# A change to a kernel

A Trainium2 kernel in raw Bass. Each change is traced through the code before it is run; then its result is given, and at the end why.

## The inputs

From the reference program:

~~~python
kernel_name = 'mk_gnn_preln_d1_gnn_r8_425aab'
_drawn_inputs = setup_inputs
def setup_inputs(seed: int=0):
    np.random.seed(seed)
    _w = jnp.asarray
    def _rec_inputs():
        import jax
        import jax.numpy as jnp
        _gk = jax.random.key(seed)
        x = -0.000202 + 1 * jax.random.normal(jax.random.fold_in(_gk, 1), (12500, 128), jnp.float32)
        _s = jax.random.randint(jax.random.fold_in(_gk, 2), (100000,), 0, 12500, jnp.int32)
        _d = jax.random.randint(jax.random.fold_in(_gk, 3), (100000,), 0, 12500, jnp.int32)
        _loop = jnp.arange(12500, dtype=jnp.int32)
        src = jnp.concatenate([_s, _d, _loop])
        dst = jnp.concatenate([_d, _s, _loop])
        _o = jnp.argsort(dst, stable=True)
        src = src[_o]
        dst = dst[_o]
        edge_attr_16 = 0.000254156 + 0.999948 * jax.random.normal(jax.random.fold_in(_gk, 11), (212500, 16), jnp.float32)
        return (x, src, dst, edge_attr_16)
    x, src, dst, edge_attr_16 = _rec_inputs()
    def _L0_gnn_setup():
        import jax, jax.numpy as jnp
        import numpy as np
        N, E = (6250, 100000)
        D, ED, L = (128, 16, 3)
        key = jax.random.key(seed)
        ks = jax.random.split(key, 16)
        inp = {'x': jax.random.normal(ks[0], (N, D), jnp.float32), 'edge_index': jax.random.randint(ks[1], (2, E), 0, N, jnp.int64), 'edge_attr': jax.random.normal(ks[2], (E, ED), jnp.float32), 'enc_w': jax.random.normal(ks[3], (D, D), jnp.float32) / np.sqrt(D), 'enc_b': jnp.zeros((D,), jnp.float32), 'edge_w': jax.random.normal(ks[4], (L, ED, D), jnp.float32) / np.sqrt(ED), 'edge_b': jnp.zeros((L, D), jnp.float32), 'mlp_w1': jax.random.normal(ks[5], (L, D, 2 * D), jnp.float32) / np.sqrt(D), 'mlp_b1': jnp.zeros((L, 2 * D), jnp.float32), 'mlp_w2': jax.random.normal(ks[6], (L, 2 * D, D), jnp.float32) / np.sqrt(2 * D), 'mlp_b2': jnp.zeros((L, D), jnp.float32), 'eps': jnp.zeros((L,), jnp.float32), 'out_w': jax.random.normal(ks[7], (D * (L + 1), D), jnp.float32) / np.sqrt(D * (L + 1)), 'out_b': jnp.zeros((D,), jnp.float32)}
        return inp
    _L0_gnn_all = _L0_gnn_setup()
    _L0_gnn_in = {k: v for k, v in _L0_gnn_all.items() if k in ('enc_w', 'enc_b', 'edge_w', 'edge_b', 'mlp_w1', 'mlp_b1', 'mlp_w2', 'mlp_b2', 'eps', 'out_w', 'out_b')}
    del _L0_gnn_all
    return {'x': x, 'src': src, 'dst': dst, 'edge_attr_16': edge_attr_16, 'L0_gnn_enc_w': _L0_gnn_in['enc_w'], 'L0_gnn_enc_b': _L0_gnn_in['enc_b'], 'L0_gnn_edge_w': _L0_gnn_in['edge_w'], 'L0_gnn_edge_b': _L0_gnn_in['edge_b'], 'L0_gnn_mlp_w1': _L0_gnn_in['mlp_w1'], 'L0_gnn_mlp_b1': _L0_gnn_in['mlp_b1'], 'L0_gnn_mlp_w2': _L0_gnn_in['mlp_w2'], 'L0_gnn_mlp_b2': _L0_gnn_in['mlp_b2'], 'L0_gnn_eps': _L0_gnn_in['eps'], 'L0_gnn_out_w': _L0_gnn_in['out_w'], 'L0_gnn_out_b': _L0_gnn_in['out_b']}
def setup_inputs(seed=0):
    import zlib
    import numpy as np
    out = dict(_drawn_inputs(seed))
    spreads = {'L0_gnn_enc_b': (0.0, 0.1),
     'L0_gnn_edge_b': (0.0, 0.1),
     'L0_gnn_mlp_b1': (0.0, 0.1),
     'L0_gnn_mlp_b2': (0.0, 0.1),
     'L0_gnn_eps': (0.0, 0.1),
     'L0_gnn_out_b': (0.0, 0.1)}
    factors = {}
    for name, (base, spread) in spreads.items():
        noise = np.random.default_rng([zlib.crc32(name.encode()), seed]).standard_normal(out[name].shape)
        drawn = base * np.exp(spread * noise) if base else spread * noise
        out[name] = jnp.asarray(drawn.astype(out[name].dtype))
    for name, factor in factors.items():
        out[name] = (out[name] * factor).astype(out[name].dtype)
    return out
~~~

## The kernel

This version passes the check below. Parts that the changes do not touch are left out, as marked.

~~~python
import concourse.bass as bass
from concourse import mybir
from contextlib import ExitStack
P = 128
D = 128
KE = 16
WIN = 64
TG = 4
HB = 8
RING = 16
UT = 4
UC = UT * P
XP = 20
NE_PS = 3
NA_PS = 2
NHOT = 4
S0 = 32
N0 = 4
def gnn_kernel(nc, x_t, src_t, dst_t, dst_g, ea_t, enc_w, enc_b, edge_w, edge_b, w1, b1, w2, b2,
               eps, out_w, out_b, out, edges):
    f32, i32 = mybir.dt.float32, mybir.dt.int32
    ALU, ACT, AX = mybir.AluOpType, mybir.ActivationFunctionType, mybir.AxisListType
    NT = x_t.shape[1] // D
    NP = NT * P
    NI = NT // UT
    NTE = src_t.shape[1]
    NG = NTE // TG
    NB = NG // HB
    NBODY = NG // RING
    SPARE = NTE - -(-edges // P)
    L = w1.shape[0]
    HC = w1.shape[2] // D
    GR = 4
    KA = TG * KE + 1
    NPARTS = NT // XP
    assert NT % XP == 0 and XP % UT == 0 and NG % (2 * RING) == 0 and NG <= P * GR and HC == 2 and NI > 8
    assert SPARE < RING * TG and NI <= NB
    h_table = [nc.dram_tensor(f"h_table{u}", (NP, D), f32).ap() for u in range(2)]
    h_rows = [h.rearrange("(t p) d -> p t d", p=P) for h in h_table]
    spans_dram = nc.dram_tensor("spans", (2, NG), i32).ap()
    ctx = ExitStack()
    with ctx:
        def sb(name, shape, dt=f32):
            return ctx.enter_context(nc.sbuf_tensor(name, shape, dt))
        def sem(name):
            return ctx.enter_context(nc.semaphore(name))
        def sems(name, n):
            return [sem(f"{name}{i}") for i in range(n)]
        out_acc = sb("out_acc", [P, NT, D])
        agg_t = sb("agg_t", [P, NP + WIN])
        rows = sb("rows", [P, RING, TG, D])
# ... lines 52 to 57 left out
        spans_i = sb("spans_i", [NG // GR, 2, GR], i32)
        base_row = sb("base_row", [1, NG], i32)
        far_row = sb("far_row", [1, NG], i32)
        span_row = sb("span_row", [1, NG], i32)
        span_max = sb("span_max", [1, 1], i32)
        later_lo = [sb(f"later_lo{i}", [1, 2 * NB]) for i in range(2)]
        ends_i = sb("ends_i", [1, NI], i32)
        ends = sb("ends", [1, NI])
        block_i = sb("block_i", [1, NB], i32)
        block_f = sb("block_f", [1, NB])
# ... lines 68 to 71 left out
        iota_i = sb("iota_i", [P, WIN], i32)
        iota = sb("iota", [P, WIN])
        iota_far = sb("iota_far", [P, WIN])
        ident = sb("ident", [P, P])
        encw = sb("encw", [P, D])
        encb = sb("encb", [P, 1])
# ... lines 78 to 82 left out
        outw = sb("outw", [P, L + 1, D])
        outb = sb("outb", [P, D])
        eps1 = sb("eps1", [P, L + 1])
        lneps = sb("lneps", [P, 1])
        first_root = sb("first_root", [P, 1])
        mean = sb("mean", [P, NT])
        dif = sb("dif", [P, NT])
        var = sb("var", [P, NT])
        vs = sb("vs", [P, NT])
        std = sb("std", [P, NT])
        rstd = sb("rstd", [P, NT])
        nmr = sb("nmr", [P, NT])
        hid = sb("hid", [P, HC, UC])
        h_t = sb("h_t", [P, UC])
        h_n = sb("h_n", [P, UT, D])
        p_hn = [rows[:, u, :, :] for u in range(2)]
        p_turned = [rows[:, 2 + u, :, :].rearrange("p t d -> p (t d)") for u in range(2)]
        p_ht = [rows[:, 4 + u, :, :].rearrange("p t d -> p (t d)") for u in range(2)]
        p_rows = [rows[:, 6 + u, :, :] for u in range(2)]
        early = rows[:, 8:12, :, :].rearrange("p r t d -> p (r t d)")
        dst_n = early[0:NG // GR, :].bitcast(i32).rearrange("c (g e) -> c g e", g=GR)
        below = early[0:1, 0:NB * NI].rearrange("a (b i) -> a b i", i=NI)
        dst_i = rows[:, 12:16, :, :].rearrange("p r t d -> p (r t d)")[:, 0:NTE].bitcast(i32)
        hot_flat = onehot[:, :, :, :].rearrange("p r t w -> p (r t w)")
        base_all = hot_flat[:, 0:NG].bitcast(i32)
        stats = hot_flat[:, NG:NG + 6 * NT].rearrange("p (t s) -> p t s", s=6)
        bank = [ctx.enter_context(nc.psum_tensor(f"bank{i}", [P, 512], f32)) for i in range(8)]
        e_ps = bank[0:NE_PS]
        agg_ps = bank[NE_PS:NE_PS + NA_PS]
        iota_ps = bank[5][:, 0:WIN]
        zh_ps, zt_ps = bank[6], bank[7]
        turn_ps, enc_ps, back_ps = bank[0:2], bank[2:4], bank[4:6]
        s_par = sem("s_par")
        s_enc = sem("s_enc")
        s_edgew = sem("s_edgew")
# ... lines 118 to 120 left out
        s_span = sem("s_span")
        s_sp_out = sem("s_sp_out")
        s_sp_in = sem("s_sp_in")
# ... lines 124 to 128 left out
        s_stats = sem("s_stats")
        s_var = sem("s_var")
        s_std = sem("s_std")
        s_norm = sem("s_norm")
        p_norm_a = sem("p_norm_a")
        p_norm_g = sem("p_norm_g")
        p_turn = sem("p_turn")
        p_moved = sem("p_moved")
        p_enc = sem("p_enc")
        p_h = sem("p_h")
        p_kept = sem("p_kept")
        p_back = sem("p_back")
        p_copied = sem("p_copied")
        outb_added = sem("outb_added")
        o0_done = sem("o0_done")
        o0_added = sem("o0_added")
        seeded0 = sem("seeded0")
# ... lines 146 to 152 left out
        seeded = sem("seeded")
        o_added = sem("o_added")
        stored = sem("stored")
        p_stored = sems("p_stored", 2)
        s_w = sem("s_w")
        idx_in = sems("idx_in", 4)
        attr_in = sems("attr_in", 2)
        gathered = sems("gathered", RING)
        e_done = sem("e_done")
# ... lines 162 to 169 left out
        s_out = sem("s_out")
        s_passed = {eng.engine: sem(f"s_passed_{name}") for name, eng in (
            ("pool", nc.gpsimd), ("act", nc.scalar), ("pe", nc.tensor), ("dve", nc.vector))}
        N_PAR = 5
        N_CONST = 10
        block = ctx.enter_context(nc.Block())
        def take(eng, s, n):
            eng.wait_ge(s, n)
            eng.sem_clear(s)
        def wait_apart(eng, s, n):
            eng.wait_ge(s, n)
            eng.sem_inc(s_passed[eng.engine], 1)
        def load_extra(eng):
            eng.wait_ge(s_ready, 1)
            return eng.value_load(extra[0:1, 0:1], min_val=0, max_val=NP // WIN + 1)
        def far_passes(eng, n, one_pass, after=None):
            with eng.If(n > 0):
                with eng.Fori(0, n):
# ... lines 188 to 190 left out
        def load_unit(eng, hb):
            return eng.value_load(unit_at[0:1, bass.ds(hb, 1)], min_val=0, max_val=NI)
        def unit_before(unit):
            return nc.s_assert_within(unit - 1, 0, NI - 1, skip_runtime_bounds_check_because=(
                "the table holds 1 to NI or 0, and 0 is branched around"))
        def load_left(eng):
            return eng.value_load(unit_at[0:1, NB:NB + 1], min_val=0, max_val=NI)
        def nodes_left(eng, first, node_body):
            with eng.If(first < NI):
                with eng.Fori(first, NI) as i:
                    node_body(i)
        @block.sync
        def _(sp):
            def load_x(part):
                t = slice(part * XP, (part + 1) * XP)
                sp.dma_start(out_acc[:, t, :], x_t[:, t.start * D:t.stop * D].rearrange("p (t d) -> p t d", d=D))\
                  .then_inc(s_x[part], 16)
            for part in range(NPARTS):
                load_x(part)
                if part == 1:
                    sp.dma_start(dst_n, dst_g.rearrange("c (g e) -> c g e", g=GR)).then_inc(s_dst, 16)
            sp.dma_start(dst_i, dst_t).then_inc(s_dst_t, 16)
            sp.wait_ge(s_zeroed, 3)
            for j in range(TG):
                cols = slice(j * D, (j + 1) * D)
                sp.dma_start(edgew[j * KE:(j + 1) * KE, :, cols], edge_w.rearrange("l k n -> k l n"))\
                  .then_inc(s_edgew, 16)
                sp.dma_start(edgew[KA - 1:KA, :, cols], edge_b.rearrange("(a l) n -> a l n", a=1))\
                  .then_inc(s_edgew, 16)
            for i in range(NI):
                sp.wait_ge(p_copied, i + 1)
                sp.dma_start(h_rows[0][:, i * UT:(i + 1) * UT, :], p_rows[i % 2]).then_inc(p_stored[i % 2], 16)
            with sp.Fori(0, L) as l:
                def far_pass():
                    with sp.Fori(0, NG) as g:
                        take(sp, f_next, 1)
                        sp.dma_start(idx[0][:, 0:TG], src_t[:, bass.ds(g * TG, TG)]).then_inc(f_idx, 16)
                        sp.dma_start(attr[0][0:KA - 1, 0:P], ea_t[:, bass.ds(g * P, P)]).then_inc(f_attr, 16)
                with sp.Fori(0, NB // 4) as c:
                    for r in range(4):
                        b = c * 4 + r
                        m = l * NB + b
                        sp.wait_ge(summed, m * HB + (S0 - 3 * HB))
                        sp.dma_start(idx[r][:, :], src_t[:, bass.ds(b * (HB * TG), HB * TG)])\
                          .then_inc(idx_in[r], 16)
                        sp.wait_ge(e_done, m * HB + (S0 - HB))
                        sp.dma_start(attr[r % 2][0:KA - 1, :], ea_t[:, bass.ds(b * (HB * P), HB * P)])\
                          .then_inc(attr_in[r % 2], 16)
                far_passes(sp, load_extra(sp), far_pass)
            with sp.Fori(0, NI) as i:
                sp.wait_ge(o_added, i + ((L - 1) * NI + 1 + N0))
                sp.dma_start(out[:, bass.ds(i * (UT * D), UT * D)].rearrange("p (t d) -> p t d", d=D),
                             out_acc[:, bass.ds(i * UT, UT), :]).then_inc(s_out, 16)
            sp.wait_ge(s_out, 16 * NI)
        @block.gpsimd
        def _(g):
# ... lines 247 to 252 left out
            g.memset(lneps[:, :], 1e-5).then_inc(s_const, 1)
            g.memset(agg_t[:, NP:NP + WIN], 0.0).then_inc(s_const, 1)
            for i in range(2):
                g.memset(later_lo[i][:, NB:2 * NB], float(2 * NP)).then_inc(s_const, 1)
# ... lines 257 to 260 left out
            for i in range(2):
                g.memset(attr[i][:, :], 1.0).then_inc(s_zeroed, 1)
            for i in range(NI):
                if i % (XP // UT) == 0:
                    g.wait_ge(s_norm, i // (XP // UT) + 1)
                if i >= 2:
                    g.wait_ge(p_turn, i - 1)
                for j in range(1, UT):
                    t = i * UT + j
                    last = g.tensor_scalar(p_hn[i % 2][:, j, :], out_acc[:, t, :], rstd[:, t:t + 1], nmr[:, t:t + 1],
                                           ALU.mult, ALU.add)
                last.then_inc(p_norm_g, 1)
            def gather(l, dst, index):
                return g.indirect_dma_start(dst, None, h_table[l % 2], bass.IndirectOffsetOnAxis(ap=index, axis=0))
            for u in range(2):
                g.wait_ge(p_stored[u], (NI + 1 - u) // 2 * 16)
            for l in range(L):
                if l:
                    g.wait_ge(stored, l * NI * 16 + 16)
                def far_pass():
                    with g.Fori(0, NG):
                        take(g, f_idx, 16)
                        for j in range(TG):
                            gather(l, rows[:, 0, j, :], idx[0][:, j:j + 1]).then_inc(f_rows, 16)
                        g.wait_ge(f_rows, 16 * TG)
                        g.inc_swdge_sem([f_rows], [16 * TG], mode="sub")
                        g.sem_inc(f_got, 1)
# ... lines 288 to 300 left out
                                    g.inc_swdge_sem([gathered[slot]], [16], mode="add")
# ... lines 302 to 306 left out
        def _(act):
            for s in (hid_ready, h_ready):
                act.sem_inc(s, N0)
            act.dma_start(encw[:, :], enc_w).then_inc(s_enc, 16)
            act.dma_start(encb[:, :], enc_b).then_inc(s_enc, 16)
            act.dma_start(b1s[:, :], b1).then_inc(s_par, 16)
            act.dma_start(b2s[:, :], b2).then_inc(s_par, 16)
            act.dma_start(eps1[:, 0:L], eps.partition_broadcast(P)).then_inc(s_par, 16)
            act.dma_start(outw[:, :, :], out_w.rearrange("(l k) n -> k l n", k=D)).then_inc(s_par, 16)
            act.dma_start(outb[:, :], out_b.partition_broadcast(P)).then_inc(s_par, 16)
            act.wait_ge(s_const, N_CONST)
            nc.scalar.activation(first_root[:, :], lneps[:, :], ACT.Sqrt, bias=lneps[:, 0:1])
            def roots(part):
                t = slice(part * XP, (part + 1) * XP)
                act.wait_ge(s_var, part + 1)
                nc.scalar.activation(std[:, t], var[:, t], ACT.Sqrt, bias=lneps[:, 0:1]).then_inc(s_std, 1)
            def normalise(i):
                if i % (XP // UT) == 0:
                    act.wait_ge(s_norm, i // (XP // UT) + 1)
                if i >= 2:
                    act.wait_ge(p_turn, i - 1)
                for j in range(1):
                    t = i * UT + j
                    last = nc.scalar.activation(p_hn[i % 2][:, j, :], out_acc[:, t, :], ACT.Relu,
                                                bias=nmr[:, t:t + 1], scale=rstd[:, t:t + 1])
                last.then_inc(p_norm_a, 1)
            def take_h0(i):
                if i == 0:
                    act.wait_ge(s_enc, 32)
                act.wait_ge(p_enc, i + 1)
                if i >= 2:
                    act.wait_ge(p_back, i - 1)
                nc.scalar.activation(p_ht[i % 2], enc_ps[i % 2][:, :], ACT.Identity, bias=encb[:, 0:1])\
                  .then_inc(p_h, 1)
                nc.scalar.activation(agg_t[:, i * UC:(i + 1) * UC], enc_ps[i % 2][:, :], ACT.Identity,
                                     bias=encb[:, 0:1]).then_inc(p_kept, 1)
            roots(0)
            normalise(0)
            for i in range(NI):
                if i + 1 < NI:
                    normalise(i + 1)
                if i >= 1:
                    take_h0(i - 1)
                if i % (XP // UT) == 1 and i // (XP // UT) + 1 < NPARTS:
                    roots(i // (XP // UT) + 1)
            take_h0(NI - 1)
            act.wait_ge(s_span, 1)
            for i in range(2):
                act.dma_start(spans_dram[i, :].rearrange("(c g) -> c g", g=GR), spans_i[:, i, :])\
                   .then_inc(s_sp_out, 16)
            act.wait_ge(s_sp_out, 32)
            act.dma_start(base_row[:, :], spans_dram[0:1, :]).then_inc(s_sp_in, 16)
            act.dma_start(far_row[:, :], spans_dram[0:1, :]).then_inc(s_sp_in, 16)
            act.dma_start(span_row[:, :], spans_dram[1:2, :]).then_inc(s_sp_in, 16)
            act.dma_start(base_all, spans_dram[0, :].partition_broadcast(P)).then_inc(s_sp_in, 16)
            act.wait_ge(s_eps, 1)
            for i in range(NI):
                act.wait_ge(o0_done, i + 1)
                cols = agg_t[:, i * UC:(i + 1) * UC]
                nc.scalar.activation(cols, cols, ACT.Identity, scale=eps1[:, 0:1]).then_inc(seeded0, 1)
            def far_pass():
                with act.Fori(0, NG):
                    take(act, f_sum, 1)
                    nc.scalar.activation(rows[:, 0, :, :], rows[:, 0, :, :], ACT.Relu).then_inc(f_msg, 1)
            n_far = load_extra(act)
            def load_weights(l):
                act.dma_start(w1s[:, :], w1[l, :, :]).then_inc(s_w, 16)
                act.dma_start(w2s[:, :, :], w2[l, :, :].rearrange("(c p) n -> p c n", p=D))\
                   .then_inc(s_w, 16)
# ... lines 376 to 395 left out
                def node_body(i):
                    relu_z(i)
                    relu_h(i)
                    store(i)
# ... lines 400 to 414 left out
        def _(pe):
# ... lines 416 to 420 left out
            def turn(i):
                pe.wait_ge(p_norm_a, i + 1)
                pe.wait_ge(p_norm_g, i + 1)
                if i >= 2:
                    pe.wait_ge(p_moved, i - 1)
                for j in range(UT):
                    last = nc.tensor.transpose(turn_ps[i % 2][:, j * P:(j + 1) * P], p_hn[i % 2][:, j, :], ident[:, :])
                last.then_inc(p_turn, 1)
            def encode(i):
                if i == 0:
                    pe.wait_ge(s_enc, 32)
                pe.wait_ge(p_moved, i + 1)
                if i >= 2:
                    pe.wait_ge(p_kept, i - 1)
                nc.tensor.matmul(enc_ps[i % 2][:, :], encw[:, :], p_turned[i % 2], start=True, stop=True)\
                  .then_inc(p_enc, 1)
            def turn_back(i):
                pe.wait_ge(p_h, i + 1)
                if i >= 2:
                    pe.wait_ge(p_copied, i - 1)
                for j in range(UT):
                    last = nc.tensor.transpose(back_ps[i % 2][:, j * P:(j + 1) * P], p_ht[i % 2][:, j * P:(j + 1) * P],
                                               ident[:, :])
                last.then_inc(p_back, 1)
            turn(0)
            for i in range(NI):
                if i + 1 < NI:
                    turn(i + 1)
                encode(i)
                if i >= 1:
                    turn_back(i - 1)
            turn_back(NI - 1)
            for i in range(NI):
                if i == 0:
                    pe.wait_ge(s_par, 16 * N_PAR)
                    pe.wait_ge(p_kept, NI)
                    pe.wait_ge(p_copied, NI)
                if i >= 8:
                    pe.wait_ge(o0_added, i - 7)
                for j in range(UT):
                    cols = slice((i * UT + j) * P, (i * UT + j + 1) * P)
                    last = nc.tensor.matmul(bank[i % 8][:, j * D:(j + 1) * D], agg_t[:, cols], outw[:, 0, :],
                                            start=True, stop=True)
                last.then_inc(o0_done, 1)
            pe.wait_ge(o0_added, NI)
            pe.wait_ge(s_edgew, 32 * TG)
            def edge_terms(dst, cols, l):
                return nc.tensor.matmul(dst[:, :], cols, edgew[:, bass.ds(l, 1), :].rearrange("p a n -> p (a n)"),
                                        start=True, stop=True)
            def window_sums(dst, slot, hot_slot):
                for j in range(TG):
                    last = nc.tensor.matmul(dst[:, 0:WIN], rows[:, slot, j, :], onehot[:, hot_slot, j, :],
                                            start=(j == 0), stop=(j == TG - 1))
                return last
            n_far = load_extra(pe)
            with pe.Fori(0, L) as l:
                def far_pass():
                    with pe.Fori(0, NG):
                        take(pe, f_attr, 16)
                        edge_terms(e_ps[0], attr[0][:, 0:P], l).then_inc(f_e, 1)
                        take(pe, f_hot, 1)
                        take(pe, f_msg, 1)
                        window_sums(agg_ps[0], 0, 0).then_inc(f_agg, 1)
# ... lines 484 to 508 left out
                def node_body(i):
                    node_z(i)
                    node_h(i)
                    node_out(i)
# ... lines 513 to 549 left out
        def _(dve):
# ... lines 551 to 556 left out
            def own(ins):
                step[0] += 1
                ins.then_inc(s_step, 1)
                dve.wait_ge(s_step, step[0])
            dve.wait_ge(s_const, N_CONST)
            own(v.tensor_copy(iota[:, :], iota_i[:, :]))
            own(v.tensor_copy(iota_far[:, :], iota[:, :]))
            own(v.tensor_copy(ends[:, :], ends_i[:, :]))
            own(v.tensor_copy(block_f[:, :], block_i[:, :]))
            def tile_stats(part, first, n):
                if first == 0:
                    dve.wait_ge(s_x[part], 16)
                for t in range(part * XP + first, part * XP + first + n):
                    v.bn_stats(stats[:, t, :], out_acc[:, t, :]).then_inc(s_stats, 1)
            def variance(part):
                t = slice(part * XP, (part + 1) * XP)
                dve.wait_ge(s_stats, (part + 1) * XP)
                own(v.tensor_tensor(dif[:, t], stats[:, t, 1], stats[:, t, 4], ALU.subtract))
                own(v.tensor_tensor(dif[:, t], dif[:, t], dif[:, t], ALU.mult))
                own(v.tensor_tensor(vs[:, t], stats[:, t, 2], stats[:, t, 5], ALU.add))
                own(v.tensor_scalar(vs[:, t], vs[:, t], 1.0 / D, None, ALU.mult))
                v.scalar_tensor_tensor(out=var[:, t], in0=dif[:, t], scalar=0.25, in1=vs[:, t], op0=ALU.mult,
                                       op1=ALU.add).then_inc(s_var, 1)
                own(v.tensor_tensor(mean[:, t], stats[:, t, 1], stats[:, t, 4], ALU.add))
            def scale_and_shift(part):
                t = slice(part * XP, (part + 1) * XP)
                dve.wait_ge(s_std, part + 1)
                own(v.reciprocal(rstd[:, t], std[:, t]))
                v.scalar_tensor_tensor(out=nmr[:, t], in0=mean[:, t], scalar=-0.5, in1=rstd[:, t], op0=ALU.mult,
                                       op1=ALU.mult).then_inc(s_norm, 1)
            def move_turned(i):
                dve.wait_ge(p_turn, i + 1)
                if i >= 2:
                    dve.wait_ge(p_enc, i - 1)
                v.tensor_scalar(p_turned[i % 2], turn_ps[i % 2][:, :], 0.0, None, ALU.max).then_inc(p_moved, 1)
            def copy_rows(i):
                dve.wait_ge(p_back, i + 1)
                if i >= 2:
                    dve.wait_ge(p_stored[i % 2], i // 2 * 16)
                v.tensor_copy(p_rows[i % 2], back_ps[i % 2][:, :].rearrange("p (t d) -> p t d", d=D))\
                 .then_inc(p_copied, 1)
            def find_spans():
                dve.wait_ge(s_dst, 16)
                own(v.tensor_reduce(lo[:, 0, :], dst_n, AX.X, ALU.min))
                own(v.tensor_reduce(lo[:, 1, :], dst_n, AX.X, ALU.max))
                own(v.tensor_tensor(span[:, :], lo[:, 1, :], lo[:, 0, :], ALU.subtract))
                own(v.tensor_copy(spans_i[:, 0, :], lo[:, 0, :]))
                v.tensor_copy(spans_i[:, 1, :], span[:, :]).then_inc(s_span, 1)
            def find_units():
                dve.wait_ge(s_sp_in, 64)
                dve.wait_ge(s_dst_t, 16)
                own(v.tensor_reduce(span_max[:, :], span_row[:, :], AX.X, ALU.max))
# ... lines 609 to 640 left out
                                    dst_i.rearrange("p (g t) -> p g t", t=TG),
                                    base_all.unsqueeze(2).broadcast_to([P, NG, TG]), ALU.subtract))
                dve.sem_inc(s_ready, 1)
            U = XP // UT
            tile_stats(0, 0, XP)
            variance(0)
            scale_and_shift(0)
            move_turned(0)
            for i in range(NI):
                part, u = i // U, i % U
                if part + 1 < NPARTS and u < 2:
                    tile_stats(part + 1, u * (XP // 2), XP // 2)
                if i + 1 < NI:
                    move_turned(i + 1)
                if part + 1 < NPARTS and u == 1:
                    variance(part + 1)
                if i >= 1:
                    copy_rows(i - 1)
                if part + 1 < NPARTS and u == 2:
                    scale_and_shift(part + 1)
            copy_rows(NI - 1)
            find_spans()
            dve.wait_ge(s_par, 16 * N_PAR)
            own(v.tensor_scalar(eps1[:, :], eps1[:, :], 1.0, None, ALU.add))
            dve.sem_inc(s_eps, 1)
            for i in range(NI):
                if i == 8:
                    find_units()
                dve.wait_ge(o0_done, i + 1)
                acc = out_acc[:, i * UT:(i + 1) * UT, :]
                v.tensor_tensor(acc, bank[i % 8][:, :].rearrange("p (t d) -> p t d", d=D), acc, ALU.add)\
                 .then_inc(o0_added, 1)
                dve.wait_ge(o0_added, i + 1)
                v.tensor_tensor(acc, acc, outb[:, :].unsqueeze(1).broadcast_to([P, UT, D]), ALU.add)\
                 .then_inc(outb_added, 1)
            dve.wait_ge(outb_added, NI)
            def one_hot(slot, numbers, g):
                return v.tensor_tensor(onehot[:, slot, :, :], numbers.unsqueeze(1).broadcast_to([P, TG, WIN]),
                                       dst_rel[:, bass.ds(g * TG, TG)].unsqueeze(2).broadcast_to([P, TG, WIN]),
                                       ALU.is_equal)
            def load_base(table, g):
                return dve.value_load(table[0:1, bass.ds(g, 1)], min_val=0, max_val=NP)
            def add_window(base, ps):
                cols = agg_t[:, bass.ds(base, WIN)]
                return v.tensor_tensor(cols, ps[:, 0:WIN], cols, ALU.add)
            def add_terms(slot, ps):
                part = rows[:, slot, :, :]
                return v.tensor_tensor(part, ps[:, :].rearrange("p (t d) -> p t d", d=D), part, ALU.add)
            def far_pass():
                v.tensor_scalar(iota_far[:, :], iota_far[:, :], float(WIN), None, ALU.add).then_inc(f_shift, 1)
                v.tensor_scalar(far_row[:, :], far_row[:, :], float(WIN), float(NP), ALU.add, ALU.min)\
                 .then_inc(f_shift, 1)
                take(dve, f_shift, 2)
                with dve.Fori(0, NG) as g:
                    dve.sem_inc(f_next, 1)
                    one_hot(0, iota_far[:, :], g).then_inc(f_hot, 1)
                    take(dve, f_e, 1)
                    take(dve, f_got, 1)
                    add_terms(0, e_ps[0]).then_inc(f_sum, 1)
                    base = load_base(far_row, g)
                    take(dve, f_agg, 1)
                    add_window(base, agg_ps[0]).then_inc(f_add, 1)
                    take(dve, f_add, 1)
# ... lines 704 to 755 left out
    rows = -(-n // (P * tiles_up_to)) * P * tiles_up_to
# ... lines 757 to 759 left out
def kernel(x, src, dst, edge_attr_16, L0_gnn_enc_w, L0_gnn_enc_b, L0_gnn_edge_w, L0_gnn_edge_b, L0_gnn_mlp_w1,
# ... lines 761 to 790 left out
    args = {k: nc.dram_tensor(k, a.shape, mybir.dt.from_np(a.dtype), kind="ExternalInput").ap()
            for k, a in arrays.items()}
    args["out"] = nc.dram_tensor("out", arrays["x_t"].shape, mybir.dt.float32, kind="ExternalOutput").ap()
# ... lines 794 to 798 left out
~~~

## The check

Each version is built for the chip and then run in the instruction-level simulator with its race detector on. The run must end, and the outputs must be finite and agree with the reference within bounds. A version can fail by a data race, a semaphore race, a deadlock, NaN or inf, wrong values, a read of memory that it has not written, or a refusal by the build. The simulator fills memory that was never written with NaN and refuses most reads of bytes that still belong to an earlier tile. The race detector takes semaphore waits and drains, with what follows from them, as order. Queue order serves between TensorE's matmuls and transposes, except in the row-tile case below; on another engine it does not order a compute instruction's write after an earlier compute instruction's read, whatever the distance. It also counts as data races, when nothing orders them, two engines on one PSUM bank and 32-partition quadrant, reads included; two matmuls from different row tiles of one tiling mode into one bank and quadrant; and two Pool instructions in which different Q7 cores both read or both write the same 16 partitions, the cores being counted from each operand's start partition. A wait on an engine's compute instruction covers its earlier compute instructions. Most reads of SBUF or PSUM bytes last written under another tensor's name are refused, padding included.

## Change 1, to the kernel above

~~~diff
--- before.py
+++ after.py
@@ -11,6 +11,7 @@
 UT = 4
 UC = UT * P
 XP = 20
+FIRST = 8
 NE_PS = 3
 NA_PS = 2
 NHOT = 4
@@ -32,8 +33,9 @@
     HC = w1.shape[2] // D
     GR = 4
     KA = TG * KE + 1
-    NPARTS = NT // XP
-    assert NT % XP == 0 and XP % UT == 0 and NG % (2 * RING) == 0 and NG <= P * GR and HC == 2 and NI > 8
+    parts = [0, FIRST] + list(range(XP, NT + 1, XP))
+    NPARTS = len(parts) - 1
+    assert NT % XP == 0 and FIRST % UT == 0 and FIRST < XP and XP % UT == 0 and NG % (2 * RING) == 0 and NG <= P * GR and HC == 2 and NI > 8
     assert SPARE < RING * TG and NI <= NB
     h_table = [nc.dram_tensor(f"h_table{u}", (NP, D), f32).ap() for u in range(2)]
     h_rows = [h.rearrange("(t p) d -> p t d", p=P) for h in h_table]
@@ -83,6 +85,7 @@
         outw = sb("outw", [P, L + 1, D])
         outb = sb("outb", [P, D])
         eps1 = sb("eps1", [P, L + 1])
+        encb1 = sb("encb1", [P, 1])
         lneps = sb("lneps", [P, 1])
         first_root = sb("first_root", [P, 1])
         mean = sb("mean", [P, NT])
@@ -95,10 +98,9 @@
         hid = sb("hid", [P, HC, UC])
         h_t = sb("h_t", [P, UC])
         h_n = sb("h_n", [P, UT, D])
-        p_hn = [rows[:, u, :, :] for u in range(2)]
-        p_turned = [rows[:, 2 + u, :, :].rearrange("p t d -> p (t d)") for u in range(2)]
-        p_ht = [rows[:, 4 + u, :, :].rearrange("p t d -> p (t d)") for u in range(2)]
-        p_rows = [rows[:, 6 + u, :, :] for u in range(2)]
+        p_hn = [rows[:, u, :, :] for u in range(4)]
+        p_rows = [rows[:, 4 + u, :, :] for u in range(4)]
+        encb_row = h_t[:, 0:D]
         early = rows[:, 8:12, :, :].rearrange("p r t d -> p (r t d)")
         dst_n = early[0:NG // GR, :].bitcast(i32).rearrange("c (g e) -> c g e", g=GR)
         below = early[0:1, 0:NB * NI].rearrange("a (b i) -> a b i", i=NI)
@@ -111,7 +113,9 @@
         agg_ps = bank[NE_PS:NE_PS + NA_PS]
         iota_ps = bank[5][:, 0:WIN]
         zh_ps, zt_ps = bank[6], bank[7]
-        turn_ps, enc_ps, back_ps = bank[0:2], bank[2:4], bank[4:6]
+        turn_ps, enc_ps, h_ps = bank[0:2], bank[2:4], bank[4:6]
+        o0_ps = [bank[i] for i in (6, 7, 0, 1)]
+        outb_ps = bank[4]
         s_par = sem("s_par")
         s_enc = sem("s_enc")
         s_edgew = sem("s_edgew")
@@ -133,12 +137,11 @@
         p_norm_a = sem("p_norm_a")
         p_norm_g = sem("p_norm_g")
         p_turn = sem("p_turn")
-        p_moved = sem("p_moved")
-        p_enc = sem("p_enc")
+        p_kept = sem("p_kept")
         p_h = sem("p_h")
-        p_kept = sem("p_kept")
-        p_back = sem("p_back")
-        p_copied = sem("p_copied")
+        p_biased = sem("p_biased")
+        h0_enc = sem("h0_enc")
+        h0_ready = sem("h0_ready")
         outb_added = sem("outb_added")
         o0_done = sem("o0_done")
         o0_added = sem("o0_added")
@@ -153,7 +156,7 @@
         seeded = sem("seeded")
         o_added = sem("o_added")
         stored = sem("stored")
-        p_stored = sems("p_stored", 2)
+        p_stored = sems("p_stored", 4)
         s_w = sem("s_w")
         idx_in = sems("idx_in", 4)
         attr_in = sems("attr_in", 2)
@@ -170,7 +173,7 @@
         s_out = sem("s_out")
         s_passed = {eng.engine: sem(f"s_passed_{name}") for name, eng in (
             ("pool", nc.gpsimd), ("act", nc.scalar), ("pe", nc.tensor), ("dve", nc.vector))}
-        N_PAR = 5
+        N_PAR = 6
         N_CONST = 10
         block = ctx.enter_context(nc.Block())
         def take(eng, s, n):
@@ -179,6 +182,8 @@
         def wait_apart(eng, s, n):
             eng.wait_ge(s, n)
             eng.sem_inc(s_passed[eng.engine], 1)
+        def part_ahead(i):
+            return (i + 7) // (XP // UT) + 1, (i + 7) % (XP // UT)
         def load_extra(eng):
             eng.wait_ge(s_ready, 1)
             return eng.value_load(extra[0:1, 0:1], min_val=0, max_val=NP // WIN + 1)
@@ -202,12 +207,12 @@
         @block.sync
         def _(sp):
             def load_x(part):
-                t = slice(part * XP, (part + 1) * XP)
+                t = slice(parts[part], parts[part + 1])
                 sp.dma_start(out_acc[:, t, :], x_t[:, t.start * D:t.stop * D].rearrange("p (t d) -> p t d", d=D))\
                   .then_inc(s_x[part], 16)
             for part in range(NPARTS):
                 load_x(part)
-                if part == 1:
+                if part == 2:
                     sp.dma_start(dst_n, dst_g.rearrange("c (g e) -> c g e", g=GR)).then_inc(s_dst, 16)
             sp.dma_start(dst_i, dst_t).then_inc(s_dst_t, 16)
             sp.wait_ge(s_zeroed, 3)
@@ -218,8 +223,8 @@
                 sp.dma_start(edgew[KA - 1:KA, :, cols], edge_b.rearrange("(a l) n -> a l n", a=1))\
                   .then_inc(s_edgew, 16)
             for i in range(NI):
-                sp.wait_ge(p_copied, i + 1)
-                sp.dma_start(h_rows[0][:, i * UT:(i + 1) * UT, :], p_rows[i % 2]).then_inc(p_stored[i % 2], 16)
+                sp.wait_ge(p_biased, i + 1)
+                sp.dma_start(h_rows[0][:, i * UT:(i + 1) * UT, :], p_rows[i % 4]).then_inc(p_stored[i % 4], 16)
             with sp.Fori(0, L) as l:
                 def far_pass():
                     with sp.Fori(0, NG) as g:
@@ -261,19 +266,19 @@
             for i in range(2):
                 g.memset(attr[i][:, :], 1.0).then_inc(s_zeroed, 1)
             for i in range(NI):
-                if i % (XP // UT) == 0:
-                    g.wait_ge(s_norm, i // (XP // UT) + 1)
-                if i >= 2:
-                    g.wait_ge(p_turn, i - 1)
+                if i * UT in parts:
+                    g.wait_ge(s_norm, parts.index(i * UT) + 1)
+                if i >= 4:
+                    g.wait_ge(p_turn, i - 3)
                 for j in range(1, UT):
                     t = i * UT + j
-                    last = g.tensor_scalar(p_hn[i % 2][:, j, :], out_acc[:, t, :], rstd[:, t:t + 1], nmr[:, t:t + 1],
+                    last = g.tensor_scalar(p_hn[i % 4][:, j, :], out_acc[:, t, :], rstd[:, t:t + 1], nmr[:, t:t + 1],
                                            ALU.mult, ALU.add)
                 last.then_inc(p_norm_g, 1)
             def gather(l, dst, index):
                 return g.indirect_dma_start(dst, None, h_table[l % 2], bass.IndirectOffsetOnAxis(ap=index, axis=0))
-            for u in range(2):
-                g.wait_ge(p_stored[u], (NI + 1 - u) // 2 * 16)
+            for u in range(4):
+                g.wait_ge(p_stored[u], (NI + 3 - u) // 4 * 16)
             for l in range(L):
                 if l:
                     g.wait_ge(stored, l * NI * 16 + 16)
@@ -308,7 +313,8 @@
             for s in (hid_ready, h_ready):
                 act.sem_inc(s, N0)
             act.dma_start(encw[:, :], enc_w).then_inc(s_enc, 16)
-            act.dma_start(encb[:, :], enc_b).then_inc(s_enc, 16)
+            act.dma_start(encb_row, enc_b.rearrange("d a -> (a d)").partition_broadcast(P)).then_inc(s_enc, 16)
+            act.dma_start(encb[:, :], enc_b).then_inc(s_par, 16)
             act.dma_start(b1s[:, :], b1).then_inc(s_par, 16)
             act.dma_start(b2s[:, :], b2).then_inc(s_par, 16)
             act.dma_start(eps1[:, 0:L], eps.partition_broadcast(P)).then_inc(s_par, 16)
@@ -317,53 +323,53 @@
             act.wait_ge(s_const, N_CONST)
             nc.scalar.activation(first_root[:, :], lneps[:, :], ACT.Sqrt, bias=lneps[:, 0:1])
             def roots(part):
-                t = slice(part * XP, (part + 1) * XP)
+                t = slice(parts[part], parts[part + 1])
                 act.wait_ge(s_var, part + 1)
-                nc.scalar.activation(std[:, t], var[:, t], ACT.Sqrt, bias=lneps[:, 0:1]).then_inc(s_std, 1)
+                nc.scalar.activation(std[:, t], var[:, t], ACT.Sqrt, bias=lneps[:, 0:1], scale=1.0 / D)\
+                  .then_inc(s_std, 1)
             def normalise(i):
-                if i % (XP // UT) == 0:
-                    act.wait_ge(s_norm, i // (XP // UT) + 1)
-                if i >= 2:
-                    act.wait_ge(p_turn, i - 1)
-                for j in range(1):
-                    t = i * UT + j
-                    last = nc.scalar.activation(p_hn[i % 2][:, j, :], out_acc[:, t, :], ACT.Relu,
-                                                bias=nmr[:, t:t + 1], scale=rstd[:, t:t + 1])
-                last.then_inc(p_norm_a, 1)
-            def take_h0(i):
-                if i == 0:
-                    act.wait_ge(s_enc, 32)
-                act.wait_ge(p_enc, i + 1)
-                if i >= 2:
-                    act.wait_ge(p_back, i - 1)
-                nc.scalar.activation(p_ht[i % 2], enc_ps[i % 2][:, :], ACT.Identity, bias=encb[:, 0:1])\
-                  .then_inc(p_h, 1)
-                nc.scalar.activation(agg_t[:, i * UC:(i + 1) * UC], enc_ps[i % 2][:, :], ACT.Identity,
-                                     bias=encb[:, 0:1]).then_inc(p_kept, 1)
+                if i * UT in parts:
+                    act.wait_ge(s_norm, parts.index(i * UT) + 1)
+                if i >= 4:
+                    act.wait_ge(p_turn, i - 3)
+                t = i * UT
+                nc.scalar.activation(p_hn[i % 4][:, 0, :], out_acc[:, t, :], ACT.Relu, bias=nmr[:, t:t + 1],
+                                     scale=rstd[:, t:t + 1]).then_inc(p_norm_a, 1)
+            def keep_turned(i):
+                act.wait_ge(p_turn, i + 1)
+                nc.scalar.activation(agg_t[:, i * UC:(i + 1) * UC], turn_ps[i % 2][:, :], ACT.Relu)\
+                  .then_inc(p_kept, 1)
             roots(0)
             normalise(0)
+            normalise(1)
+            roots(1)
             for i in range(NI):
-                if i + 1 < NI:
-                    normalise(i + 1)
-                if i >= 1:
-                    take_h0(i - 1)
-                if i % (XP // UT) == 1 and i // (XP // UT) + 1 < NPARTS:
-                    roots(i // (XP // UT) + 1)
-            take_h0(NI - 1)
-            act.wait_ge(s_span, 1)
-            for i in range(2):
-                act.dma_start(spans_dram[i, :].rearrange("(c g) -> c g", g=GR), spans_i[:, i, :])\
-                   .then_inc(s_sp_out, 16)
-            act.wait_ge(s_sp_out, 32)
-            act.dma_start(base_row[:, :], spans_dram[0:1, :]).then_inc(s_sp_in, 16)
-            act.dma_start(far_row[:, :], spans_dram[0:1, :]).then_inc(s_sp_in, 16)
-            act.dma_start(span_row[:, :], spans_dram[1:2, :]).then_inc(s_sp_in, 16)
-            act.dma_start(base_all, spans_dram[0, :].partition_broadcast(P)).then_inc(s_sp_in, 16)
+                keep_turned(i)
+                part, u = part_ahead(i)
+                if part < NPARTS and u == 4:
+                    roots(part)
+                if i + 2 < NI:
+                    normalise(i + 2)
             act.wait_ge(s_eps, 1)
             for i in range(NI):
-                act.wait_ge(o0_done, i + 1)
-                cols = agg_t[:, i * UC:(i + 1) * UC]
-                nc.scalar.activation(cols, cols, ACT.Identity, scale=eps1[:, 0:1]).then_inc(seeded0, 1)
+                if i == 2:
+                    act.wait_ge(s_span, 1)
+                    for u in range(2):
+                        act.dma_start(spans_dram[u, :].rearrange("(c g) -> c g", g=GR), spans_i[:, u, :])\
+                           .then_inc(s_sp_out, 16)
+                if i == 4:
+                    act.wait_ge(s_sp_out, 32)
+                    act.dma_start(base_row[:, :], spans_dram[0:1, :]).then_inc(s_sp_in, 16)
+                    act.dma_start(far_row[:, :], spans_dram[0:1, :]).then_inc(s_sp_in, 16)
+                    act.dma_start(span_row[:, :], spans_dram[1:2, :]).then_inc(s_sp_in, 16)
+                    act.dma_start(base_all, spans_dram[0, :].partition_broadcast(P)).then_inc(s_sp_in, 16)
+                act.wait_ge(h0_enc, i + 1)
+                if i >= 2:
+                    act.wait_ge(o0_done, i - 1)
+                nc.scalar.activation(hid[:, i % 2, :], enc_ps[i % 2][:, :], ACT.Identity, bias=encb[:, 0:1])\
+                  .then_inc(h0_ready, 1)
+                nc.scalar.activation(agg_t[:, i * UC:(i + 1) * UC], enc_ps[i % 2][:, :], ACT.Identity,
+                                     bias=encb1[:, 0:1], scale=eps1[:, 0:1]).then_inc(seeded0, 1)
             def far_pass():
                 with act.Fori(0, NG):
                     take(act, f_sum, 1)
@@ -422,46 +428,46 @@
                 pe.wait_ge(p_norm_a, i + 1)
                 pe.wait_ge(p_norm_g, i + 1)
                 if i >= 2:
-                    pe.wait_ge(p_moved, i - 1)
+                    pe.wait_ge(p_kept, i - 1)
                 for j in range(UT):
-                    last = nc.tensor.transpose(turn_ps[i % 2][:, j * P:(j + 1) * P], p_hn[i % 2][:, j, :], ident[:, :])
+                    last = nc.tensor.transpose(turn_ps[i % 2][:, j * P:(j + 1) * P], p_hn[i % 4][:, j, :], ident[:, :])
                 last.then_inc(p_turn, 1)
-            def encode(i):
-                if i == 0:
-                    pe.wait_ge(s_enc, 32)
-                pe.wait_ge(p_moved, i + 1)
+            def h0_rows(i):
+                pe.wait_ge(p_kept, i + 1)
                 if i >= 2:
-                    pe.wait_ge(p_kept, i - 1)
-                nc.tensor.matmul(enc_ps[i % 2][:, :], encw[:, :], p_turned[i % 2], start=True, stop=True)\
-                  .then_inc(p_enc, 1)
-            def turn_back(i):
-                pe.wait_ge(p_h, i + 1)
+                    pe.wait_ge(p_biased, i - 1)
+                for j in range(UT):
+                    cols = slice((i * UT + j) * P, (i * UT + j + 1) * P)
+                    last = nc.tensor.matmul(h_ps[i % 2][:, j * D:(j + 1) * D], agg_t[:, cols], encw[:, :],
+                                            start=True, stop=True)
+                last.then_inc(p_h, 1)
+            def h0_turned(i):
                 if i >= 2:
-                    pe.wait_ge(p_copied, i - 1)
+                    pe.wait_ge(seeded0, i - 1)
+                nc.tensor.matmul(enc_ps[i % 2][:, :], encw[:, :], agg_t[:, i * UC:(i + 1) * UC], start=True, stop=True)\
+                  .then_inc(h0_enc, 1)
+            def o0(i):
+                pe.wait_ge(h0_ready, i + 1)
+                if i >= 4:
+                    pe.wait_ge(o0_added, i - 3)
                 for j in range(UT):
-                    last = nc.tensor.transpose(back_ps[i % 2][:, j * P:(j + 1) * P], p_ht[i % 2][:, j * P:(j + 1) * P],
-                                               ident[:, :])
-                last.then_inc(p_back, 1)
+                    last = nc.tensor.matmul(o0_ps[i % 4][:, j * D:(j + 1) * D], hid[:, i % 2, j * P:(j + 1) * P],
+                                            outw[:, 0, :], start=True, stop=True)
+                last.then_inc(o0_done, 1)
             turn(0)
+            pe.wait_ge(s_enc, 32)
             for i in range(NI):
                 if i + 1 < NI:
                     turn(i + 1)
-                encode(i)
-                if i >= 1:
-                    turn_back(i - 1)
-            turn_back(NI - 1)
+                h0_rows(i)
+            pe.wait_ge(p_kept, NI)
+            pe.wait_ge(s_par, 16 * N_PAR)
+            h0_turned(0)
             for i in range(NI):
-                if i == 0:
-                    pe.wait_ge(s_par, 16 * N_PAR)
-                    pe.wait_ge(p_kept, NI)
-                    pe.wait_ge(p_copied, NI)
-                if i >= 8:
-                    pe.wait_ge(o0_added, i - 7)
-                for j in range(UT):
-                    cols = slice((i * UT + j) * P, (i * UT + j + 1) * P)
-                    last = nc.tensor.matmul(bank[i % 8][:, j * D:(j + 1) * D], agg_t[:, cols], outw[:, 0, :],
-                                            start=True, stop=True)
-                last.then_inc(o0_done, 1)
+                if i + 1 < NI:
+                    h0_turned(i + 1)
+                o0(i)
+            pe.wait_ge(seeded0, NI)
             pe.wait_ge(o0_added, NI)
             pe.wait_ge(s_edgew, 32 * TG)
             def edge_terms(dst, cols, l):
@@ -559,42 +565,34 @@
                 ins.then_inc(s_step, 1)
                 dve.wait_ge(s_step, step[0])
             dve.wait_ge(s_const, N_CONST)
-            own(v.tensor_copy(iota[:, :], iota_i[:, :]))
-            own(v.tensor_copy(iota_far[:, :], iota[:, :]))
-            own(v.tensor_copy(ends[:, :], ends_i[:, :]))
-            own(v.tensor_copy(block_f[:, :], block_i[:, :]))
             def tile_stats(part, first, n):
                 if first == 0:
                     dve.wait_ge(s_x[part], 16)
-                for t in range(part * XP + first, part * XP + first + n):
+                for t in range(parts[part] + first, parts[part] + first + n):
                     v.bn_stats(stats[:, t, :], out_acc[:, t, :]).then_inc(s_stats, 1)
             def variance(part):
-                t = slice(part * XP, (part + 1) * XP)
-                dve.wait_ge(s_stats, (part + 1) * XP)
+                t = slice(parts[part], parts[part + 1])
+                dve.wait_ge(s_stats, parts[part + 1])
                 own(v.tensor_tensor(dif[:, t], stats[:, t, 1], stats[:, t, 4], ALU.subtract))
-                own(v.tensor_tensor(dif[:, t], dif[:, t], dif[:, t], ALU.mult))
+                own(v.scalar_tensor_tensor(out=dif[:, t], in0=dif[:, t], scalar=0.25 * D, in1=dif[:, t], op0=ALU.mult,
+                                           op1=ALU.mult))
                 own(v.tensor_tensor(vs[:, t], stats[:, t, 2], stats[:, t, 5], ALU.add))
-                own(v.tensor_scalar(vs[:, t], vs[:, t], 1.0 / D, None, ALU.mult))
-                v.scalar_tensor_tensor(out=var[:, t], in0=dif[:, t], scalar=0.25, in1=vs[:, t], op0=ALU.mult,
-                                       op1=ALU.add).then_inc(s_var, 1)
+                v.tensor_tensor(var[:, t], dif[:, t], vs[:, t], ALU.add).then_inc(s_var, 1)
                 own(v.tensor_tensor(mean[:, t], stats[:, t, 1], stats[:, t, 4], ALU.add))
             def scale_and_shift(part):
-                t = slice(part * XP, (part + 1) * XP)
+                t = slice(parts[part], parts[part + 1])
                 dve.wait_ge(s_std, part + 1)
                 own(v.reciprocal(rstd[:, t], std[:, t]))
                 v.scalar_tensor_tensor(out=nmr[:, t], in0=mean[:, t], scalar=-0.5, in1=rstd[:, t], op0=ALU.mult,
                                        op1=ALU.mult).then_inc(s_norm, 1)
-            def move_turned(i):
-                dve.wait_ge(p_turn, i + 1)
-                if i >= 2:
-                    dve.wait_ge(p_enc, i - 1)
-                v.tensor_scalar(p_turned[i % 2], turn_ps[i % 2][:, :], 0.0, None, ALU.max).then_inc(p_moved, 1)
-            def copy_rows(i):
-                dve.wait_ge(p_back, i + 1)
-                if i >= 2:
-                    dve.wait_ge(p_stored[i % 2], i // 2 * 16)
-                v.tensor_copy(p_rows[i % 2], back_ps[i % 2][:, :].rearrange("p (t d) -> p t d", d=D))\
-                 .then_inc(p_copied, 1)
+            def bias_rows(i):
+                dve.wait_ge(p_h, i + 1)
+                if i == 0:
+                    dve.wait_ge(s_enc, 32)
+                if i >= 4:
+                    dve.wait_ge(p_stored[i % 4], i // 4 * 16)
+                v.tensor_tensor(p_rows[i % 4], h_ps[i % 2][:, :].rearrange("p (t d) -> p t d", d=D),
+                                encb_row.unsqueeze(1).broadcast_to([P, UT, D]), ALU.add).then_inc(p_biased, 1)
             def find_spans():
                 dve.wait_ge(s_dst, 16)
                 own(v.tensor_reduce(lo[:, 0, :], dst_n, AX.X, ALU.min))
@@ -641,37 +639,46 @@
                                     dst_i.rearrange("p (g t) -> p g t", t=TG),
                                     base_all.unsqueeze(2).broadcast_to([P, NG, TG]), ALU.subtract))
                 dve.sem_inc(s_ready, 1)
-            U = XP // UT
-            tile_stats(0, 0, XP)
+            tile_stats(0, 0, FIRST)
             variance(0)
+            tile_stats(1, 0, 4)
             scale_and_shift(0)
-            move_turned(0)
+            tile_stats(1, 4, XP - FIRST - 4)
+            variance(1)
+            tile_stats(2, 0, 5)
+            scale_and_shift(1)
+            tile_stats(2, 5, 5)
             for i in range(NI):
-                part, u = i // U, i % U
-                if part + 1 < NPARTS and u < 2:
-                    tile_stats(part + 1, u * (XP // 2), XP // 2)
-                if i + 1 < NI:
-                    move_turned(i + 1)
-                if part + 1 < NPARTS and u == 1:
-                    variance(part + 1)
-                if i >= 1:
-                    copy_rows(i - 1)
-                if part + 1 < NPARTS and u == 2:
-                    scale_and_shift(part + 1)
-            copy_rows(NI - 1)
+                bias_rows(i)
+                part, u = part_ahead(i)
+                if part == 2 and u < 4:
+                    tile_stats(2, 10 if u == 2 else 14, 4 if u == 2 else 6)
+                elif part < NPARTS and u < 4:
+                    tile_stats(part, u * (XP // 4), XP // 4)
+                if part < NPARTS and u == 3:
+                    variance(part)
+                if part < NPARTS and u == 4:
+                    scale_and_shift(part)
             find_spans()
+            own(v.tensor_copy(iota[:, :], iota_i[:, :]))
+            own(v.tensor_copy(iota_far[:, :], iota[:, :]))
+            own(v.tensor_copy(ends[:, :], ends_i[:, :]))
+            own(v.tensor_copy(block_f[:, :], block_i[:, :]))
             dve.wait_ge(s_par, 16 * N_PAR)
             own(v.tensor_scalar(eps1[:, :], eps1[:, :], 1.0, None, ALU.add))
+            own(v.tensor_tensor(encb1[:, :], encb[:, :], eps1[:, 0:1], ALU.mult))
             dve.sem_inc(s_eps, 1)
+            own(v.tensor_copy(outb_ps.rearrange("p (t d) -> p t d", d=D),
+                              outb[:, :].unsqueeze(1).broadcast_to([P, UT, D])))
             for i in range(NI):
-                if i == 8:
+                if i == 6:
                     find_units()
                 dve.wait_ge(o0_done, i + 1)
                 acc = out_acc[:, i * UT:(i + 1) * UT, :]
-                v.tensor_tensor(acc, bank[i % 8][:, :].rearrange("p (t d) -> p t d", d=D), acc, ALU.add)\
+                v.tensor_tensor(acc, o0_ps[i % 4][:, :].rearrange("p (t d) -> p t d", d=D), acc, ALU.add)\
                  .then_inc(o0_added, 1)
                 dve.wait_ge(o0_added, i + 1)
-                v.tensor_tensor(acc, acc, outb[:, :].unsqueeze(1).broadcast_to([P, UT, D]), ALU.add)\
+                v.tensor_tensor(acc, outb_ps.rearrange("p (t d) -> p t d", d=D), acc, ALU.add)\
                  .then_inc(outb_added, 1)
             dve.wait_ge(outb_added, NI)
             def one_hot(slot, numbers, g):
~~~

### Trace

1. Hunks in order.
- `FIRST = 8`; `parts = [0, 8, 20, 40, ...]`. With 12500 rows padded so that `NT % XP == 0`, NT = 100, NI = 25, parts = [0, 8, 20, 40, 60, 80, 100], NPARTS = 6.
- New `encb1`. `p_hn` takes rows slots 0-3, `p_rows` slots 4-7, `encb_row = h_t[:, 0:D]`.
- Banks: `turn_ps` 0-1, `enc_ps` 2-3, `h_ps` 4-5, `o0_ps` 6, 7, 0, 1, `outb_ps = bank[4]`.
- Semaphores: `p_biased`, `h0_enc`, `h0_ready` new; four `p_stored`; `N_PAR = 6`; `part_ahead`.
- SP: loads by `parts`, stores on `p_biased`.
- Pool: normalise four deep.
- ACT: `encb_row` DMA, `scale=1.0 / D`, `keep_turned`, second loop writing `hid` and `agg_t`.
- PE: `h0_rows`, `h0_turned`, `o0`.
- DVE: variance rescaled, `bias_rows`, new stats schedule, iota copies moved later, copy into `outb_ps`.

2. Counts. `s_par` gets encb, b1s, b2s, eps1, outw, outb: six DMAs, 96 = `16 * N_PAR`. `s_enc` gets encw and encb_row: 32. `s_x` and `enc_b`'s layout are defined in left-out lines; so are the edge bodies, `node_z` and `relu_h`.

3. Stats schedule. `part_ahead(i)`: i=0 gives (2,2), i=1 (2,3), i=2 (2,4), i=3 (3,0), i=7 (3,4), i=12 (4,4), i=17 (5,4), i=18 gives part 6. Part 2 tiles: 0-4, 5-9 before the loop, 10-13 at i=0, 14-19 at i=1, then `variance(2)` waits `s_stats >= 40`: 8+12+20 = 40. Parts 3-5 take 4×5 tiles each. Every tile is covered once.

4. Arithmetic. Old: var = 0.25·dif² + vs/D. New: var = 0.25·D·dif² + vs, then Sqrt with scale 1/D and bias eps: same value. `agg_t` seed = enc·eps1 + encb·eps1 = (enc+encb)(1+eps), with `encb1 = encb * eps1[:, 0:1]` taken after the +1. `keep_turned` applies Relu to all four tiles, as `move_turned` did. `h0_rows` gives turnedᵀ·encw, node-major, plus the broadcast bias row.

5. Can the first loop stall on `roots`? ACT `roots(2)` follows `keep_turned(2)` and waits `s_var >= 3`, given at DVE i=1 after `bias_rows(1)`, which needs `p_h >= 2`. PE reaches `h0_rows(1)` after `turn(2)`, needing `normalise(2)` (ACT i=0, `s_norm >= 2` from `scale_and_shift(1)`, before the DVE loop). DVE `scale_and_shift(2)` at i=2 needs `bias_rows(2)`, hence `h0_rows(2)`, `turn(3)`, `normalise(3)` at ACT i=1: earlier than `roots(2)`. `normalise(5)` (tile 20, `s_norm >= 3`) comes at ACT i=3, satisfied. Part 3: `roots(3)` at i=7, `normalise(10)` at i=8; DVE i=7 needs `turn(8)`, `normalise(8)` at i=6. No cycle forms.

6. First-loop buffers. `p_hn[i % 4]` rewrite waits `p_turn >= i-3`, the transposes of i-4. `turn(i)` waits `p_kept >= i-1`, freeing bank i%2 from `keep_turned(i-2)`. `h0_rows(i)` waits `p_biased >= i-1`. `bias_rows(4)` waits `p_stored[0] >= 16`; `bias_rows(24)` waits 96. Pool's totals: u=0 (28//4 = 7)·16, u=1..3 six each: 25 stores. One DMA per semaphore is in flight, since the next store follows a `bias_rows` that waited for the previous one.

7. The dropped `pe.wait_ge(p_copied, NI)`. It guarded banks 4-5 against the old eight-bank `o0`. The second PE loop now touches only 2, 3, 6, 7, 0, 1. Banks 0-1 are freed by `pe.wait_ge(p_kept, NI)`. Later PE use of banks 4-5 follows `o0_added >= NI`, which DVE gives after all `bias_rows`.

8. Second loop, `agg_t`. ACT rewrites columns i after `h0_enc >= i+1`; that matmul is the last PE reader, and covers `h0_rows(i)`. `h0_turned(i)` waits `seeded0 >= i-1`, the second ACT read of bank i%2 at i-2, covering the first. `hid[:, i % 2]` waits `o0_done >= i-1`. `o0(i)` waits `o0_added >= i-3`. Progress: `find_units` at DVE i=6 needs ACT i=4's DMAs; ACT i=4 needs `o0_done >= 3`, free of DVE waits; `s_span` comes before `s_eps`. The `base_all` DMA and `stats` use disjoint columns of `hot_flat`. The chain runs to the end.

9. `outb_ps` write. `own(v.tensor_copy(outb_ps...))` writes fp32 to bank 4, a legal PSUM write. The last PE write is `h0_rows(24)` (24%2 = 0), waited through `p_h >= 25`. Is the DVE write ordered after DVE's own read of bank 4 in `bias_rows(24)`? Between them `find_spans` and the copies run `own(...)`, each waiting on a later DVE instruction, which covers the earlier read. The add has one PSUM input, `outb_ps`, with `acc` in SBUF. On form: `bank[i]` is a tensor handle; every other use indexes it first (`bank[5][:, 0:WIN]`, `o0_ps[i % 4][:, :].rearrange`), whereas `outb_ps.rearrange` is called on the handle. The Trainium skill does not say how the builder treats that; no finding rests on it.

10. Who next writes bank 4? `agg_ps = bank[3:5]`, so `agg_ps[1]` is bank 4, written by PE in the edge phase. The last DVE read of `outb_ps` is trip 24's second add, which increments `outb_added` to 25. PE's printed waits before the edge phase are `seeded0 >= NI`, `o0_added >= NI`, `s_edgew`, and `s_ready` in `load_extra`. `o0_added = 25` comes from the add just before that read, so it does not cover it; `s_ready` comes at i=6. The ordering must come through the operands: `window_sums` reads `onehot[:, hot_slot]`, last written by DVE's `one_hot`, which comes after `dve.wait_ge(outb_added, NI)`. A matmul into bank 4 needs a wait on a `one_hot`, as `take(pe, f_hot, 1)` shows in the far pass, and that wait covers the read. Each group opens with `start=(j == 0)`, so the bias left in bank 4 is overwritten; the Trainium skill page "PSUM — Partial Sum Buffer" states that the first matmul overwrites what it writes.

11. Remaining new accesses. `hid` is read by `o0(24)` on PE and rewritten by ACT's `relu_z`, which depends on a later PE matmul. `h_t[:, 0:D]` is last read by `bias_rows(24)`; ACT's wait `s_eps` follows it through `own`. `encb` is read by ACT after `s_eps`, which follows DVE's `s_par` wait. `eps1[:, L]` handling is unchanged. Pool gathers into slots 0-3 follow `p_stored`, hence `p_biased`, `p_h`, and all transposes. Banks 2-3 as `e_ps[2]`/`agg_ps[0]` are freed by the added `pe.wait_ge(seeded0, NI)`. `out_acc` adds follow `o0_done`, downstream of both normalisers. Iota copies precede `find_units`; their writes of `iota`, `ends` and `block_f` are each held by `own`. If `iota_ps` (bank 5) is filled in the left-out opening lines, the move does not show there.

12. Weighing. Counts, arithmetic and waits agree in steps 2-8. The riskiest new access is the DVE read of bank 4 as `outb_ps` against PE's later `agg_ps[1]` writes; `dve.wait_ge(outb_added, NI)` ahead of every `one_hot` closes it. The residual risks are the unindexed `outb_ps.rearrange` at build time and the left-out edge lines. The forecast is that this version passes.

Verdict before the run: it passes the check (chance of passing: 62 in 100).

### Result

The version passed the check. It also gave the right result on a Trainium2 chip.

## Why change 1 passed

A near version failed with a data race:

~~~text
PsumBankConflict: PSUM bank conflict (core 0): PE WRITE(bank2) and the earlier Activation READ(bank2) both use PSUM bank 2, partitions 0-31, and nothing orders them: the earlier instruction is Activation instruction #121 and engine PE is only synchronized with Activation instructions through #120.
Prior Instruction I-3733 : ACT Activation out=[dt.float32@agg_t_set+12288:[[12864, 128], [1, 512]]] in=[dt.float32@bank2_set:[[512, 128], [1, 512]], dt.float32@encb1_set:[[1, 128], [1, 1]], dt.float32@eps1_set:[[4, 128], [1, 1]], 0] func=ActivationFunctionType.Identity  update:S[seeded0]++1
[cut]
~~~

From that version to this one:

~~~diff
--- before.py
+++ after.py
@@ -468,4 +468,5 @@
                     h0_turned(i + 1)
                 o0(i)
+            pe.wait_ge(seeded0, NI)
             pe.wait_ge(o0_added, NI)
             pe.wait_ge(s_edgew, 32 * TG)
~~~

The most fragile place is bank 2, which has two names: `enc_ps = bank[2:4]` and `e_ps = bank[0:NE_PS]`, so `enc_ps[0]` is `e_ps[2]`. ScalarE reads `enc_ps[i % 2]` twice per trip. The first read increments `h0_ready`, the second `seeded0`.

With NI = 25 the last trip is i = 24, on bank 2. Of ScalarE's semaphores `o0(24)` waits only for `h0_ready`, so it covers the first read alone. `o0_added` comes from VectorE after `o0_done` and adds nothing about the second read.

The near version's message names that second read: I-3733 reads bank2, encb1 and eps1, writes `agg_t` at 12288 = 24 × 512 and updates `seeded0`. It is Activation #121, while PE is synchronized only through #120. The message as cut does not print the PE instruction. It is likely an edge-term matmul into `e_ps[2]`.

`pe.wait_ge(seeded0, NI)` closes the gap. The earlier kernel needed no such line, because `pe.wait_ge(p_kept, NI)` covered its last ScalarE read of `enc_ps`.

The rule comes from the message: two engines on one bank and quadrant need an order. The Trainium skill page "PSUM — Partial Sum Buffer" says such a collision raises an error and returns wrong data. No run of the near version on a chip is shown.

The trace in hindsight. Step 11 decided it, naming `pe.wait_ge(seeded0, NI)` as what frees banks 2-3 for `e_ps[2]` and `agg_ps[0]`. That is the wait whose absence the near version's run reports. Step 12 ranked bank 4 as the riskiest access, while the only fault a run shows is on bank 2.

Step 1's NT = 100 was inferred from left-out padding code. The message confirms it: row 12864 = 100 × 128 + 64. Step 10 inferred the main edge loop's wait on `one_hot` from the far pass, and step 11 inferred `relu_z`'s waits; both lie in left-out lines. The pass shows that those accesses are ordered, though not by which waits, and it settles the unindexed `outb_ps.rearrange` doubt of step 9.

To carry over. When a change moves an engine's reads of a PSUM bank to just before a phase that reuses the bank under another name, find the last instruction that reads it. Check that what TensorE waits for covers that instruction, as its own semaphore or that of a later compute instruction of its engine does, and the one of the read before it does not.
